# A change to a kernel

A Trainium2 kernel in raw Bass. Each change is traced through the code before it is run; then its result is given, and at the end why.

## The inputs

From the reference program:

~~~python
kernel_name = 'mk_gnn_preln_d2_gnn_r8_460af6'
~~~

The reference program's inputs, by name, type and shape:

~~~text
x: float32 [1250, 512]
src: int32 [21250]
dst: int32 [21250]
node_vec1: float32 [1250, 1]
L0_gnn_f_w1: float32 [64, 16]
L0_gnn_f_b1: float32 [16]
L0_gnn_f_w2: float32 [16, 16]
L0_gnn_f_b2: float32 [16]
L0_gnn_s1_w: float32 [4, 16, 512]
L0_gnn_s1_b: float32 [4, 512]
L0_gnn_b1_w: float32 [4, 16, 512]
L0_gnn_b1_b: float32 [4, 512]
L0_gnn_wq: float32 [4, 512, 512]
L0_gnn_bq: float32 [4, 512]
L0_gnn_wk: float32 [4, 512, 512]
L0_gnn_bk: float32 [4, 512]
L0_gnn_wv: float32 [4, 512, 512]
L0_gnn_bv: float32 [4, 512]
L0_gnn_wo: float32 [4, 512, 512]
L0_gnn_bo: float32 [4, 512]
L0_gnn_s2_w: float32 [4, 16, 512]
L0_gnn_s2_b: float32 [4, 512]
L0_gnn_b2_w: float32 [4, 16, 512]
L0_gnn_b2_b: float32 [4, 512]
L0_gnn_m_w1: float32 [4, 512, 512]
L0_gnn_m_b1: float32 [4, 512]
L0_gnn_m_w2: float32 [4, 512, 512]
L0_gnn_m_b2: float32 [4, 512]
L1_gnn_W1: float32 [512, 512]
L1_gnn_b1: float32 [512]
L1_gnn_W2: float32 [512, 512]
L1_gnn_b2: float32 [512]
~~~

## The kernel

This version passes the check below. Parts that the changes do not touch are left out, as marked.

~~~python
from contextlib import ExitStack
import concourse.bass as bass
from concourse import mybir
ALU = mybir.AluOpType
ACT = mybir.ActivationFunctionType
F32 = mybir.dt.float32
F32R = mybir.dt.float32r
F16 = mybir.dt.float16
BF16 = mybir.dt.bfloat16
I32 = mybir.dt.int32
AX_X = mybir.AxisListType.X
N = 1250
D = 512
E = 21250
L = 4
# ... lines 16 to 19 left out
T = 125
NT = N // T
W = 2 * T
NC = NT // 2
KD = D // 128
# ... lines 25 to 27 left out
KC = 96
# ... lines 29 to 31 left out
BIG = 1e38
# ... lines 33 to 36 left out
AHEAD = 1
AHEAD_OF = "sb y yT yTp zC v_e ct ct_t ct_e bst_out bmask bdone ttr Te zB k_e Tp cnt_out q_st qg wa vt".split()
LOW_ROWS = 112
def build(nc, x, src, dst, node_vec1, f_w1, f_b1, f_w2, f_b2, s1_w, s1_b, b1_w, b1_b, wq, bq, wk, bk, wv, bv,
          wo, bo, s2_w, s2_b, b2_w, b2_b, m_w1, m_b1, m_w2, m_b2, g_W1, g_b1, g_W2, g_b2, out):
    counts_dram = nc.dram_tensor("counts_scratch", [N, N], F32, kind="Internal").ap()
    q_dram = nc.dram_tensor("q_scratch", [NC, 128, KD * W], F32, kind="Internal").ap()
    bias_dram = nc.dram_tensor("edge_bias_scratch", [N, N], F32, kind="Internal").ap()
    with ExitStack() as ctx:
        at = [(nc.sbuf_base + 31) // 32 * 32]
        def place(name, shape, dt, where):
            return nc.alloc_sbuf_tensor_at(name, shape, dt, offset=where)
# ... lines 49 to 61 left out
        r_kv = region(2 * 4 * KD * N + 2 * 4 * NT * D)
# ... lines 63 to 66 left out
        xn = pbuf[:, 0:2 * D].rearrange("p (u d) -> p u d", u=2)
# ... lines 68 to 70 left out
        wa = place("wa", [128, 3, 2, KD, D], F32R, r_pt)
# ... lines 72 to 74 left out
        r_wm = region(4 * 3 * KD * D)
        wm = place("wm", [128, 3, KD, D], F32, r_wm)
        WO = wm[:, 0]
        wa_raw = place("wa_raw", [128, 3, KD, D], F32, r_kv)
# ... lines 79 to 87 left out
        qg = place("qg", [128, 2, KD, W], F32R, r_qg)
        yT = place("yT", [128, 2, KD, W], F32R, r_qg)
        qc = sb("qc", [128, KD, W])
        condS = sb("condS", [KC, N], F32R)
        condc = sb("condc", [KC, W], F32R)
        ident = sb("ident", [128, 128])
        cols = sb("cols", [128, 3 * L * KD + KD])
# ... lines 95 to 103 left out
        ztmp = sb("ztmp", [T, 2, D])
# ... lines 105 to 109 left out
        dis = sb("dis", [T, NT])
# ... lines 111 to 113 left out
        def packer(start, end):
            cur = [start]
            def pack(name, shape, dt=F32):
                here = cur[0]
                n = 1
                for k in shape[1:]:
                    n *= k
                cur[0] += (n * (2 if dt in (F16, BF16) else 4) + 31) // 32 * 32
                assert cur[0] <= end + 31, (name, cur[0] - start)
                return place(name, shape, dt, here)
            return pack
        kv_end = r_kv + 2 * 4 * (KD * N + NT * D)
        late = packer(r_kv, kv_end)
        counts = late("counts", [T, NT, N])
        disb = late("disb", [128, N])
        aggT = late("aggT", [128, KD, N])
        ones = late("ones", [T, 128])
        hs = place("hs", [T, NT, D], F32, r_wm)
        W2 = place("W2", [128, KD, D], F32, r_pt + 2 * 4 * KD * D)
# ... lines 133 to 139 stand in the diff
        oh_src = early("oh_src", [T, QUAD, N], BF16)
        oh_dst = early("oh_dst", [T, QUAD, T + 1], BF16)
        iota16 = early("iota16", [T, N], F16)
        iota_i = early("iota_i", [T, N], I32)
        zeros16 = early("zeros16", [T, D], BF16)
        edge_i = early("edge_i", [128, 4, T], I32)
        edge_f = early("edge_f", [128, 4, T])
        edgeT = early("edgeT", [T, 2, ECP])
        nb = early("nb", [2 * NFREQ, N])
# ... lines 149 to 161 stand in the diff
        fw2 = early("fw2", [C, C])
        fb = early("fb", [C, 2])
        freq_i = early("freq_i", [2 * NFREQ, 1], I32)
        freq = early("freq", [2 * NFREQ, 1])
        offs = early("offs", [2 * NFREQ, 1])
        brow = early("brow", [3 * L * KD + KD, 128])
        low_i = early("low_i", [128, NT + 1], I32)
        low = early("low", [128, NT + 1])
        mm_ = early("mm_", [128, 2, 6])
        cand = early("cand", [128, 2, 2 * NT])
        rel = early("rel", [128, 2, 2 * NT])
        red = early("red", [2 * NT, 1])
        rtab = early("rtab", [1, 6 * NT])
        tab = early("tab", [1, 3 * NT], I32)
        tab0 = early("tab0", [1, NT], I32)
        ps = ctx.enter_context(nc.psum_tensor("ps", [128, 8, 512], F32))
        psf = ps[:, :, :].rearrange("p b n -> p (b n)")
        ps_S = psf[0:T, 0:N]
# ... lines 180 to 182 left out
        ps_q = ps[:, 6:8, :]
        s = {}
        for name in ("x_ld edge_ld small_ld brow_ld ident consts edge_f edge_t edgeT brow_t cols emb_u emb_r emb_f emb emb_h "
                     "h1 cond_mm condT rm rel cand cand_t red red_t tab prefix tabi onehot oh_used ct_mm ct ct_t ct_e "
                     "i_st bmax bln bmask bdone bst_out cnt_out condS0 condS lnhi lnS onesr "
                     "bn stats lnv r0 nw xn sb ysc y yTp yT condc condc_used "
                     "ldA ldLN ldO ldM q_mm q_e k_mm k_e v_mm v_e "
                     "S ttr exp dmx rden P Tp Te PV oT wo_mm zt zB st0 st1 qg qgh q_st q_ld khi vt vhi Thi wa_hi wa wm_hi wmS yThi hhi hraw ldG "
                     "h_mm h_e o_mm zct zC "
                     "g_cnt g_x g_xz g_A g_dg g_diag g_bc g_disb g_hs_mm g_hs g_ag g_agd g_agT g_ft g_fin g_fz g_out z0 settled").split():
# ... lines 193 to 196 left out
        def settled(eng):
            eng.sem_inc(s["settled"], 1)
        @block.sync
        def _(sp):
# ... lines 201 to 204 left out
            sp.dma_start(nb[:, :], node_vec1.rearrange("n a -> a n").to_broadcast([2 * NFREQ, N])).then_inc(s["small_ld"], 16)
# ... lines 206 to 209 left out
            for i, b in enumerate((bq, bk, m_b1)):
                sp.dma_start(brow[i * L * KD:(i + 1) * L * KD, :], b.rearrange("l (k p) -> (l k) p", p=128)).then_inc(s["brow_ld"], 16)
            sp.dma_start(brow[3 * L * KD:3 * L * KD + KD, :], g_b1.rearrange("(k p) -> k p", p=128)).then_inc(s["brow_ld"], 16)
            for t in range(NT):
                sp.dma_start(z[:, t, :], x[t * T:(t + 1) * T, :]).then_inc(s["x_ld"], 16)
            def load_w(slot, w, name):
                sp.dma_start(slot, w.rearrange("(k p) n -> p k n", p=128)).then_inc(s[name], 16)
# ... lines 217 to 220 left out
            def load_attn(l, to):
                load_w(to[:, 0], lay(wv, l), "ldA")
                load_w(to[:, 1], lay(wk, l), "ldA")
                load_w(to[:, 2], lay(wq, l), "ldA")
                sp.dma_start(bvb[:, :], row(bv, l).to_broadcast([T, D])).then_inc(s["ldA"], 16)
# ... lines 226 to 231 left out
            def load_o(l):
                load_w(WO, lay(wo, l), "ldO")
                sp.dma_start(bob[:, :], row(bo, l).to_broadcast([T, D])).then_inc(s["ldO"], 16)
            def load_m(l):
                load_w(wm[:, 1], lay(m_w1, l), "ldM")
                load_w(wm[:, 2], lay(m_w2, l), "ldM")
                sp.dma_start(b2b[:, :], row(m_b2, l).to_broadcast([T, D])).then_inc(s["ldM"], 16)
# ... lines 239 to 244 left out
                return q_dram[c] if isinstance(c, int) else q_dram[bass.ds(c, 1)].rearrange("a p n -> (a p) n")
            qc_flat = qc[:, :, :].rearrange("p k n -> p (k n)")
# ... lines 247 to 255 stand in the diff
                sp.dma_start(by_tile[0][:, :, bass.ds(t * T, T)], cblk[:, :, :]).then_inc(s["cnt_out"], 16)
# ... lines 257 to 262 stand in the diff
                    sp.dma_start(q_view(c), qc_flat).then_inc(s["q_st"], 16)
                sp.wait_ge(s["q_mm"], KD * NC * (l + 1))
                settled(sp)
                for u in range(2):
                    load_bias(0, u)
                sp.wait_ge(s["q_st"], AHEAD + 16 * NC * (l + 1))
                settled(sp)
                sp.dma_start(qc_flat, q_view(0)).then_inc(s["q_ld"], 16)
                sp.wait_ge(s["lnS"], 2 * l + 1)
                settled(sp)
                load_ln(l, s2_w, s2_b, b2_w, b2_b)
                with sp.Fori(0, NC - 1) as g:
                    G = l * NC + g
                    sp.wait_ge(s["qg"], AHEAD + H * (G + 1))
                    sp.dma_start(qc_flat, q_view(g + 1)).then_inc(s["q_ld"], 16)
                    for u in range(2):
                        sp.wait_ge(s["ttr"], AHEAD + (UNITS * G + UNITS - 1 + u))
                        load_bias(g + 1, u)
                sp.wait_ge(s["lnS"], 2 * l + 2)
                settled(sp)
                if not last:
                    load_ln(l + 1, s1_w, s1_b, b1_w, b1_b)
                sp.wait_ge(s["PV"], H * NC * (l + 1))
                settled(sp)
# ... lines 287 to 295 stand in the diff
                    load_o(l + 1)
                sp.wait_ge(s["zC"], AHEAD + (2 * NC * (l + 1)))
# ... lines 298 to 316 stand in the diff
            sp.wait_ge(s["g_out"], 16 * NT)
        @block.gpsimd
        def _(pool):
# ... lines 320 to 326 left out
            g.iota(iota_i[:, :], pattern=[[1, N]], base=0, channel_multiplier=0).then_inc(s["consts"], 1)
# ... lines 328 to 349 left out
            pool.wait_ge(s["consts"], 12)
            g.memset(condS[:, :].bitcast(F32), 0.0).then_inc(s["consts"], 1)
# ... lines 352 to 360 stand in the diff
                settled(pool)
                g.tensor_tensor(wa[:, i, 1], raw[:, i], wa[:, i, 0].bitcast(F32), ALU.subtract).then_inc(s["wa"], 1)
            pool.wait_ge(s["emb_h"], len(COLS))
# ... lines 364 to 381 stand in the diff
                settled(pool)
                g.tensor_copy(lnS[:, :, :], lnw[:, :, :]).then_inc(s["lnhi"], 1)
                pool.wait_ge(s["lnhi"], i + 1)
                settled(pool)
                q = slice(32, 32 + C + 1)
                g.tensor_tensor(lnS[q, :, :], lnw[q, :, :], lnS[q, :, :].bitcast(F32), ALU.subtract).then_inc(s["lnS"], 1)
                pool.wait_ge(s["lnS"], i + 1)
                settled(pool)
            def cond_chunk(f, c):
# ... lines 391 to 396 stand in the diff
                g.tensor_copy(qg[:, 0, h, :], qc[:, h, :]).then_inc(s["qgh"], 1)
                pool.wait_ge(s["qgh"], H * G + h + 1)
                settled(pool)
                g.tensor_tensor(qg[:, 1, h, :], qc[:, h, :], qg[:, 0, h, :].bitcast(F32), ALU.subtract).then_inc(s["qg"], 1)
            def v_split(l, c):
                for u in range(2):
                    i = 2 * (l * NC + c) + u
                    pool.wait_ge(s["vt"], AHEAD + i + 1)
                    settled(pool)
                    vh = V[:, 0, bass.ds(2 * c + u, 1), :].rearrange("p a d -> p (a d)")
                    vl = V[:, 1, bass.ds(2 * c + u, 1), :].rearrange("p a d -> p (a d)")
# ... lines 408 to 417 stand in the diff
                v_split(l, NC - 1)
                pool.wait_ge(s["v_mm"], NC * (l + 1))
                settled(pool)
                for h in range(H):
                    q_head(l * NC, h)
                with pool.Fori(0, NC - 1) as g_:
                    G = l * NC + g_
                    for h in range(H):
                        pool.wait_ge(s["S"], UNITS * G + 2 * h + 2)
                        q_head(G + 1, h)
# ... lines 428 to 435 stand in the diff
        def _(act):
            sc = nc.scalar
# ... lines 438 to 442 left out
            sc.activation(h1T[:, :], psf[0:C, 0:N], ACT.Silu, bias=fb[:, 0:1]).then_inc(s["h1"], 1)
# ... lines 444 to 452 left out
            for t in range(NT):
                sc.activation(z[:, t, :], z[:, t, :], ACT.Relu, bias=dis_b[:, t:t + 1], scale=dis[:, t:t + 1]).then_inc(s["z0"], 1)
            with act.Fori(0, NT) as t:
                act.wait_ge(s["ct_mm"], t + 1)
                act.wait_ge(s["ct_t"], AHEAD + 3 * t)
                sc.activation(ct, ps_S, ACT.Copy, accum_out=deg[:, bass.ds(t, 1)]).then_inc(s["ct"], 1)
                act.wait_ge(s["cnt_out"], AHEAD + 16 * t)
                act.wait_ge(s["bmask"], AHEAD + t)
                for p, (a, b) in enumerate(PIECES):
                    act.wait_ge(s["ct_t"], AHEAD + (t * 3 + p + 1))
                    sc.activation(cblk[:, a:b, :], ps_T[0:T, p, 0:(b - a) * T].rearrange("p (t n) -> p t n", n=T),
                                  ACT.Copy).then_inc(s["ct_e"], 1)
                act.wait_ge(s["bmax"], t + 1)
                sc.activation(blk_ln[:, :, :], blk_max[:, :, :], ACT.Ln).then_inc(s["bln"], 1)
            def rsqrt0(f):
                act.wait_ge(s["stats"], f + 1)
                sc.activation(lnv[:, :], mv[:, :, 1], ACT.Ln, bias=eps[:, :]).then_inc(s["lnv"], 1)
                act.wait_ge(s["lnv"], f + 1)
                sc.activation(r0[:, :], lnv[:, :], ACT.Exp, scale=-0.5).then_inc(s["r0"], 1)
            def yT_out(f):
                act.wait_ge(s["yTp"], AHEAD + f + 1)
                sc.activation(yT[:, 0].rearrange("p (a k) n -> p a (k n)", a=2), ps_yT[:, :, 0:2 * W], ACT.Copy).then_inc(s["yThi"], 1)
            def q_out(l, c):
                act.wait_ge(s["q_st"], AHEAD + 16 * (l * NC + c))
                act.wait_ge(s["qg"], AHEAD + H * NC * l)
                for j in range(KD):
                    act.wait_ge(s["q_mm"], KD * (l * NC + c) + (j | 1) + 1)
                    sc.activation(qc[:, j, :], ps_q[:, j // 2, (j % 2) * W:(j % 2 + 1) * W], ACT.Identity,
                                  bias=cols[:, bass.ds(l * KD + j, 1)], scale=SCALE).then_inc(s["q_e"], 1)
            def k_out(l, c):
                for j in range(KD):
                    act.wait_ge(s["k_mm"], KD * (l * NC + c) + (j | 1) + 1)
                    sc.activation(kT[:, 0, j, bass.ds(c * W, W)], ps_yT[:, j // 2, (j % 2) * W:(j % 2 + 1) * W], ACT.Identity,
                                  bias=cols[:, bass.ds(l * KD + (L * KD + j), 1)]).then_inc(s["khi"], 1)
            def h_out(l, c):
                for j in range(KD):
                    act.wait_ge(s["h_mm"], KD * (l * NC + c) + (j | 1) + 1)
                    for o, name in ((hT[:, 0, j, :], "hhi"), (qc[:, j, :], "hraw")):
                        sc.activation(o, ps_q[:, j // 2, (j % 2) * W:(j % 2 + 1) * W], ACT.Relu,
                                      bias=cols[:, bass.ds(2 * L * KD + l * KD + j, 1)]).then_inc(s[name], 1)
# ... lines 493 to 497 left out
            def exp_unit(U, u):
                act.wait_ge(s["ttr"], AHEAD + U + 1)
                if u is not None:
# ... lines 501 to 507 left out
            def attn_out(G, h):
                act.wait_ge(s["PV"], H * G + h + 1)
                sc.activation(outTg[:, h, :], ps_q[:, h % 2, 0:W], ACT.Copy).then_inc(s["oT"], 1)
            def attn_group(G, last):
                for k in range(UNITS):
                    h, u = k // 2, k % 2
                    turn_out(UNITS * G + k, h, u)
                    if k + 2 < UNITS or not last:
                        exp_unit(UNITS * G + k + 2, u)
# ... lines 517 to 525 stand in the diff
                    q_out(l, c)
                    k_out(l, c)
                yT_out(f + NC - 1)
# ... lines 529 to 532 left out
                with act.Fori(0, NC - 1) as g_:
                    attn_group(l * NC + g_, False)
                attn_group(l * NC + NC - 1, True)
# ... lines 536 to 553 stand in the diff
                    rsqrt0(fg + c + 1)
            for j in range(KD):
                act.wait_ge(s["g_agd"], j + 1)
                sc.activation(aggT[:, j, :], aggT[:, j, :], ACT.Relu,
                              bias=cols[:, 3 * L * KD + j:3 * L * KD + j + 1]).then_inc(s["g_agT"], 1)
        @block.vector
        def _(dve):
# ... lines 561 to 568 left out
            v.tensor_scalar(freq[:, :], freq_i[:, :], 1.0 / 16, None, ALU.mult).then_inc(s["prefix"], 1)
            dve.wait_ge(s["prefix"], 2)
            dve.wait_ge(s["small_ld"], 16 * 5)
            v.tensor_scalar(ph[:, :], nb[:, :], freq[:, 0:1], offs[:, 0:1], ALU.mult, ALU.add).then_inc(s["emb_u"], 1)
            dve.wait_ge(s["emb_u"], 1)
            v.tensor_scalar(phr[:, :], ph[:, :], MAGIC, -MAGIC, ALU.add, ALU.add).then_inc(s["emb_r"], 1)
# ... lines 575 to 577 left out
            for hf, r in ((0, 128), (1, EC - 128)):
                v.tensor_reduce(mm_[0:r, hf, 0:1], edge_f[0:r, 2 + hf, :], AX_X, ALU.max)
                v.tensor_reduce(mm_[0:r, hf, 1:2], edge_f[0:r, 2 + hf, :], AX_X, ALU.min)
                v.tensor_scalar(mm_[0:r, hf, 4:5], low[0:r, NT:NT + 1], -1.0, float(ECP - 128 * hf), ALU.mult, ALU.add)
                e = v.tensor_scalar(mm_[0:r, hf, 5:6], low[0:r, NT:NT + 1], float(1 + 128 * hf), None, ALU.add)
            e.then_inc(s["rm"], 1)
            dve.wait_ge(s["rm"], 1)
            for hf, r in ((0, 128), (1, EC - 128)):
                v.tensor_scalar(mm_[0:r, hf, 2:3], mm_[0:r, hf, 1:2], float(-T), None, ALU.add)
# ... lines 587 to 589 left out
            for hf, r in ((0, 128), (1, EC - 128)):
                e = v.scalar_tensor_tensor(out=rel[0:r, hf, 0:NT], in0=low[0:r, 0:NT], scalar=mm_[0:r, hf, 2:3],
                                           in1=rel[0:r, hf, NT:2 * NT], op0=ALU.is_gt, op1=ALU.mult)
            e.then_inc(s["rel"], 1)
            dve.wait_ge(s["rel"], 2)
            for hf, r in ((0, 128), (1, EC - 128)):
                v.tensor_scalar(cand[0:r, hf, 0:NT], rel[0:r, hf, 0:NT], mm_[0:r, hf, 4:5], None, ALU.mult)
                e = v.tensor_scalar(cand[0:r, hf, NT:2 * NT], rel[0:r, hf, 0:NT], mm_[0:r, hf, 5:6], None, ALU.mult)
# ... lines 598 to 602 left out
            v.tensor_copy(cols[:, L * KD:], ps[:, 6, L * KD:3 * L * KD + KD]).then_inc(s["cols"], 1)
# ... lines 604 to 628 left out
            v.tensor_copy(condS[32:32 + C + 1, :], condT[:, :]).then_inc(s["condS0"], 1)
            dve.wait_ge(s["condS0"], 1)
            v.tensor_tensor(condS[64:64 + C + 1, :], condT[:, :], condS[0:C + 1, :].bitcast(F32), ALU.subtract).then_inc(s["condS"], 1)
# ... lines 632 to 640 left out
            v.scalar_tensor_tensor(out=dis_a[:, :], in0=mv_all[:, :, 1], scalar=EPS, in1=dis0[:, :], op0=ALU.add,
                                   op1=ALU.mult).then_inc(s["i_st"], 1)
            dve.wait_ge(s["i_st"], 5)
            v.tensor_tensor(dis_b[:, :], dis_a[:, :], dis0[:, :], ALU.mult).then_inc(s["i_st"], 1)
            dve.wait_ge(s["i_st"], 6)
            v.tensor_scalar(dis_a[:, :], dis_b[:, :], -0.5, 1.5, ALU.mult, ALU.add).then_inc(s["i_st"], 1)
            dve.wait_ge(s["i_st"], 7)
            v.tensor_tensor(dis[:, :], dis_a[:, :], dis0[:, :], ALU.mult).then_inc(s["i_st"], 1)
            dve.wait_ge(s["i_st"], 8)
            v.scalar_tensor_tensor(out=dis_b[:, :], in0=mv_all[:, :, 0], scalar=-1.0, in1=dis[:, :], op0=ALU.mult,
                                   op1=ALU.mult).then_inc(s["i_st"], 1)
            with dve.Fori(0, NT) as t:
# ... lines 653 to 655 left out
                with dve.Fori(0, quads) as i:
                    used = dve.snap((before + i) * QUAD)
                    chunk0 = dve.snap((first + i * QUAD).with_bounds(min_val=0, max_val=ECP - QUAD))
                    for b in range(QUAD):
# ... lines 660 to 662 left out
                        v.tensor_scalar(oh_src[:, b, :], iota16[:, :], edgeT[:, 0, bass.ds(chunk0 + b, 1)], None,
                                        ALU.is_equal).then_inc(s["onehot"], 1)
            def front_stats(f, c):
                for u in range(2):
                    e = v.bn_stats(stats[:, u, :], tile_of(c, u))
                e.then_inc(s["bn"], 1)
                dve.wait_ge(s["bn"], f + 1)
                settled(dve)
                for u in range(2):
                    e = v.bn_aggr(mv[:, u, :], stats[:, u, :])
                e.then_inc(s["stats"], 1)
# ... lines 674 to 676 left out
            def front_norm(f, c):
                dve.wait_ge(s["r0"], f + 1)
                dve.wait_ge(s["stats"], f + 1)
                v.scalar_tensor_tensor(out=nt_a[:, :], in0=mv[:, :, 1], scalar=EPS, in1=r0[:, :], op0=ALU.add,
                                       op1=ALU.mult).then_inc(s["nw"], 1)
                dve.wait_ge(s["nw"], 4 * f + 1)
                v.tensor_tensor(nt_b[:, :], nt_a[:, :], r0[:, :], ALU.mult).then_inc(s["nw"], 1)
                dve.wait_ge(s["nw"], 4 * f + 2)
                v.tensor_scalar(nt_c[:, :], nt_b[:, :], -0.5, 1.5, ALU.mult, ALU.add).then_inc(s["nw"], 1)
                dve.wait_ge(s["nw"], 4 * f + 3)
                v.tensor_tensor(rstd[:, :], nt_c[:, :], r0[:, :], ALU.mult).then_inc(s["nw"], 1)
                dve.wait_ge(s["nw"], 4 * f + 4)
                for u in range(2):
                    e = v.tensor_scalar(xn[:, u, :], tile_of(c, u), mv[:, u, 0:1], rstd[:, u:u + 1], ALU.subtract, ALU.mult)
                e.then_inc(s["xn"], 1)
            def front_mod(f):
                dve.wait_ge(s["sb"], AHEAD + f + 1)
                dve.wait_ge(s["xn"], f + 1)
                dve.wait_ge(s["yTp"], AHEAD + f)
                for u in range(2):
                    e = v.scalar_tensor_tensor(out=y[:, u, :], in0=ps_sb[:, u, 0, :], scalar=1.0, in1=xn[:, u, :],
                                               op0=ALU.add, op1=ALU.mult)
                e.then_inc(s["ysc"], 1)
                dve.wait_ge(s["ysc"], f + 1)
                for u in range(2):
                    e = v.tensor_tensor(y[:, u, :], y[:, u, :], ps_sb[:, u, 1, :], ALU.add)
                e.then_inc(s["y"], 1)
            def yT_low(f):
                dve.wait_ge(s["yThi"], f + 1)
                v.tensor_tensor(yT[:, 1].rearrange("p (a k) n -> p a (k n)", a=2), ps_yT[:, :, 0:2 * W],
                                yT[:, 0].bitcast(F32).rearrange("p (a k) n -> p a (k n)", a=2), ALU.subtract).then_inc(s["yT"], 1)
            def h_low(l, c):
                for j in range(KD):
                    dve.wait_ge(s["hraw"], KD * (l * NC + c) + j + 1)
                    v.tensor_tensor(hT[:, 1, j, :], qc[:, j, :], hT[:, 0, j, :].bitcast(F32), ALU.subtract).then_inc(s["h_e"], 1)
# ... lines 712 to 721 left out
            def v_out(l, c):
                dve.wait_ge(s["ldA"], 64 * (l + 1))
                dve.wait_ge(s["v_mm"], l * NC + c + 1)
                dve.wait_ge(s["v_e"], AHEAD + 2 * (l * NC + c))
                for u in range(2):
                    v.tensor_tensor(ztmp[:, u, :], ps_q[0:T, u, :], bvb[:, :], ALU.add).then_inc(s["vt"], 1)
            def score_max(G, U, u, first):
# ... lines 729 to 732 left out
                settled(dve)
                v.tensor_tensor_reduce(out=P[:, u, :], in0=ps_S, in1=bt[:, u, :], scale=-1.0, scalar=FLOOR,
                                       op0=ALU.add, op1=ALU.min, accum_out=nmx[:, u:u + 1]).then_inc(s["ttr"], 1)
            def normalise(U, u):
# ... lines 737 to 741 left out
                v.tensor_scalar(P[:, u, :], P[:, u, :], rden[:, u:u + 1], None, ALU.mult).then_inc(s["P"], 1)
# ... lines 743 to 748 left out
            def attn_add(l, g_):
                dve.wait_ge(s["ldO"], 32 * (l + 1))
                G = l * NC + g_
                for u in range(2):
                    dve.wait_ge(s["wo_mm"], 2 * G + u + 1)
                    v.tensor_tensor(ztmp[:, u, :], ps_q[0:T, u, :], bob[:, :], ALU.add).then_inc(s["zt"], 1)
                for u in range(2):
                    dve.wait_ge(s["zt"], 2 * G + u + 1)
                    v.tensor_tensor(tile_of(g_, u), tile_of(g_, u), ztmp[:, u, :], ALU.add).then_inc(s["zB"], 1)
            def mlp_add(l, c):
                dve.wait_ge(s["ldM"], 48 * (l + 1))
                a = l * NC + c
                for u in range(2):
                    dve.wait_ge(s["o_mm"], 2 * a + u + 1)
                    v.tensor_tensor(ztmp[:, u, :], ps_q[0:T, u, :], b2b[:, :], ALU.add).then_inc(s["zct"], 1)
                for u in range(2):
                    dve.wait_ge(s["zct"], 2 * a + u + 1)
                    v.tensor_tensor(tile_of(c, u), tile_of(c, u), ztmp[:, u, :], ALU.add).then_inc(s["zC"], 1)
            def attn_chunk(l, g_, last):
                G = l * NC + g_
                for k in range(UNITS):
                    n = k + 2
                    if n < UNITS or not last:
                        score_max(G + n // UNITS, UNITS * G + n, n % 2, False)
                    turn_low(UNITS * G + k, k // 2, k % 2)
# ... lines 774 to 787 stand in the diff
                    front_norm(f + c + 1, c + 1)
                    k_out(l, c)
                    front_mod(f + c + 1)
                    v_out(l, c)
                yT_low(f + NC - 1)
# ... lines 793 to 797 left out
                with dve.Fori(0, NC - 1) as g_:
# ... lines 799 to 802 left out
                f2 = 2 * NC * l + NC
                front_stats(f2, 0)
                front_norm(f2, 0)
                front_mod(f2)
                split_m(l, 0)
                split_m(l, 1)
                with dve.Fori(0, NC - 1) as c:
                    yT_low(f2 + c)
                    front_stats(f2 + c + 1, c + 1)
                    front_norm(f2 + c + 1, c + 1)
                    h_low(l, c)
# ... lines 814 to 821 stand in the diff
            dve.wait_ge(s["g_dg"], 4)
            v.tensor_tensor(dis_a[:, :], dis_a[:, :], dis0[:, :], ALU.mult).then_inc(s["g_dg"], 1)
            dve.wait_ge(s["g_dg"], 5)
            v.tensor_scalar(dis_b[:, :], dis_a[:, :], -0.5, 1.5, ALU.mult, ALU.add).then_inc(s["g_dg"], 1)
# ... lines 826 to 832 stand in the diff
            dve.wait_ge(s["g_cnt"], 16 * NT)
# ... lines 834 to 859 stand in the diff
            for j in range(KD):
                dve.wait_ge(s["g_ag"], j + 1)
                o = 1536 * (j % 2)
                v.tensor_tensor(aggT[:, j, :], psf[:, o:o + N], disb[:, :], ALU.mult).then_inc(s["g_agd"], 1)
            for t in range(NT):
                dve.wait_ge(s["g_hs_mm"], NT + t + 1)
                v.tensor_scalar(hs[:, t, :], ps_q[0:T, t % 2, :], dis[:, t:t + 1], None, ALU.mult).then_inc(s["g_hs"], 1)
            for t in range(NT):
                dve.wait_ge(s["g_ft"], t + 1)
                v.scalar_tensor_tensor(out=ztmp[:, t % 2, :], in0=ps[0:T, t % 2, :], scalar=dis[:, t:t + 1], in1=bvb[:, :],
                                       op0=ALU.mult, op1=ALU.add).then_inc(s["g_fin"], 1)
                dve.wait_ge(s["g_fin"], t + 1)
                v.tensor_tensor(z[:, t, :], z[:, t, :], ztmp[:, t % 2, :], ALU.add).then_inc(s["g_fz"], 1)
        @block.tensor
        def _(pe):
# ... lines 875 to 884 left out
            nb_ = 3 * L * KD + KD
# ... lines 886 to 904 left out
            with pe.Fori(0, NT) as t:
# ... lines 906 to 922 left out
                pe.wait_ge(s["ct_e"], AHEAD + 3 * t)
                for p, (a, b) in enumerate(PIECES):
                    for m in range(a, b):
                        e = turn(ps_T[0:T, p, (m - a) * T:(m - a + 1) * T], ct[:, m * T:(m + 1) * T], ident[0:T, 0:T])
                    e.then_inc(s["ct_t"], 1)
# ... lines 928 to 931 left out
            def scale_bias(f, i):
                pe.wait_ge(s["condc"], f + 1)
                pe.wait_ge(s["lnS"], i + 1)
                pe.wait_ge(s["y"], AHEAD + f)
                for u in range(2):
                    for a in range(2):
                        e = mm(ps_sb[:, u, a, :], condc[:, u * T:(u + 1) * T], lnS[:, a, :], start=True, stop=True)
                e.then_inc(s["sb"], 1)
            def turn_y(f, k_e=None):
                pe.wait_ge(s["y"], AHEAD + f + 1)
                pe.wait_ge(s["yT"], AHEAD + f)
                if k_e is not None:
                    pe.wait_ge(s["k_e"], AHEAD + k_e)
                for k in range(KD):
                    for u in range(2):
                        o = (k % 2) * W + u * T
                        e = turn(ps_yT[:, k // 2, o:o + T], y[:, u, k * 128:(k + 1) * 128], ident[0:T, 0:T])
                e.then_inc(s["yTp"], 1)
# ... lines 950 to 955 left out
            def nodes(u, lhs, w):
                for k in range(KD):
                    e = product(ps_q[0:T, u, :], lambda i: lhs[:, i, k, u * T:(u + 1) * T], lambda i: w[:, i, k, :],
                                k == 0, k == KD - 1)
                return e
            def project(l, c, more):
                a, f = l * NC + c, 2 * NC * l + c
                pe.wait_ge(s["yT"], AHEAD + f + 1)
                pe.wait_ge(s["wa"], AHEAD + 3 * (l + 1))
                pe.wait_ge(s["vt"], AHEAD + 2 * a)
                features(ps_q, WQ, yT, "q_mm")
                features(ps_yT, WK, yT, "k_mm")
                if more:
                    scale_bias(f + 1, 2 * l)
                pe.wait_ge(s["q_e"], KD * (a + 1))
                for u in range(2):
                    e = nodes(u, yT, WV)
# ... lines 973 to 992 stand in the diff
                for a, b in COLS:
                    e = product(psf[0:T, a:b], lambda i: qg[:, i, h, u * T:(u + 1) * T], lambda i: kT[:, i, h, a:b], True, True)
# ... lines 995 to 1002 left out
            def attend(G, h, part):
# ... lines 1004 to 1010 left out
                for m in ms:
                    e = product(ps_q[:, h % 2, 0:W], lambda i: V[:, i, m, h * DH:(h + 1) * DH], lambda i: PT[:, h % 2, i, m, :],
# ... lines 1013 to 1015 left out
            def attn_group(l, g_, last):
                G = l * NC + g_
                for k in range(UNITS):
                    n = k + 2
                    if n < UNITS or not last:
# ... lines 1021 to 1026 left out
                pe.wait_ge(s["ldO"], 32 * (l + 1))
                for u in range(2):
# ... lines 1029 to 1040 stand in the diff
                pe.wait_ge(s["k_e"], AHEAD + KD * NC * (l + 1))
                pe.wait_ge(s["v_e"], AHEAD + 2 * NC * (l + 1))
                for u in range(2):
                    scores(l * NC, UNITS * NC * l + u, 0, u)
                with pe.Fori(0, NC - 1) as g_:
# ... lines 1046 to 1049 left out
                scale_bias(2 * NC * l + NC, 2 * l + 1)
                turn_y(2 * NC * l + NC)
# ... lines 1052 to 1068 stand in the diff
                e = mm(psf[:, a:b], ones[:, :], diags[:, a:b], start=True, stop=True)
            e.then_inc(s["g_bc"], 1)
            pe.wait_ge(s["g_disb"], 1)
            pe.wait_ge(s["g_A"], 1)
            pe.wait_ge(s["g_hs"], NT)
            for j in range(KD):
# ... lines 1075 to 1077 left out
                for a, b in COLS:
                    for m in range(NT):
                        e = mm(psf[:, o + a:o + b], hs[:, m, j * 128:(j + 1) * 128], counts[:, m, a:b],
# ... lines 1081 to 1084 left out
            for t in range(NT):
                if t >= 2:
                    pe.wait_ge(s["g_hs"], NT + t - 1)
                for k in range(KD):
                    e = mm(ps_q[0:T, t % 2, :], aggT[:, k, t * T:(t + 1) * T], W2[:, k, :], start=(k == 0), stop=(k == KD - 1))
                e.then_inc(s["g_hs_mm"], 1)
            pe.wait_ge(s["g_hs"], 2 * NT)
            for t in range(NT):
                if t >= 2:
                    pe.wait_ge(s["g_fin"], t - 1)
                for m in range(NT):
                    e = mm(ps[0:T, t % 2, :], counts[:, m, t * T:(t + 1) * T], hs[:, m, :], start=(m == 0), stop=(m == NT - 1))
# ... lines 1097 to 1101 left out
def kernel(**inputs):
# ... lines 1103 to 1112 left out
    args.append(nc.dram_tensor("out_0_dram", (N, D), F32, kind="ExternalOutput").ap())
# ... lines 1114 to 1116 left out
~~~

## The check

Each version is built for the chip and then run in the instruction-level simulator with its race detector on. The run must end, and the outputs must be finite and agree with the reference within bounds. A version can fail by a data race, a semaphore race, a deadlock, NaN or inf, wrong values, a read of memory that it has not written, or a refusal by the build. The simulator fills memory that was never written with NaN and refuses most reads of bytes that still belong to an earlier tile.

## Change 1, to the kernel above

~~~diff
--- before.py
+++ after.py
@@ -133,7 +133,7 @@
         late2 = packer(r_bt, r_bt + 2 * 4 * N)
         diags = late2("diags", [T, N])
         xs = late2("xs", [T, 2, D])
-        early = packer(r_kv, kv_end)
+        early = packer(r_kv, kv_end - (4 * N + 24))
         early2 = packer(r_bt, r_bt + 2 * 4 * N)
         embT = early2("embT", [2 * NFREQ, N])
         h1T = early("h1T", [C, N])
@@ -149,13 +149,14 @@
         ph = early("ph", [2 * NFREQ, N])
         phr = early("phr", [2 * NFREQ, N])
         condT = early("condT", [C + 1, N])
-        cblk = early("cblk", [T, NT, T])
-        blk_max = early("blk_max", [T, NT, T])
-        blk_ln = early("blk_ln", [T, NT, T])
-        blk_bias = early("blk_bias", [T, NT, T])
+        cblk = place("cblk", [T, NT, T], F32, kv_end - (4 * N + 24))
+        early4 = packer(r_wm, r_wm + 4 * 3 * KD * D)
+        blk_max = early4("blk_max", [T, NT, T])
+        blk_mask = early4("blk_mask", [T, NT, T])
+        blk_ln = early4("blk_ln", [T, NT, T])
+        blk_bias = early4("blk_bias", [T, NT, T])
         ct = pbuf[:, 0:N]
         early3 = packer(r_qg, r_qg + 2 * 4 * KD * W)
-        blk_mask = early3("blk_mask", [T, NT, T])
         stats_all = early3("stats_all", [T, NT, 6])
         mv_all = early3("mv_all", [T, NT, 2])
         fw1 = early("fw1", [2 * NFREQ, C])
@@ -247,9 +248,6 @@
             load_attn(0, wm)
             sp.wait_ge(s["consts"], 14)
             load_ln(0, s1_w, s1_b, b1_w, b1_b)
-            sp.wait_ge(s["wa"], AHEAD + 3)
-            load_o(0)
-            load_m(0)
             by_tile = [d.rearrange("(a p) m -> p a m", p=T) for d in (counts_dram, bias_dram)]
             with sp.Fori(0, NT) as t:
                 sp.wait_ge(s["ct_e"], AHEAD + 3 * (t + 1))
@@ -257,6 +255,11 @@
                 sp.wait_ge(s["bdone"], AHEAD + t + 1)
                 sp.dma_start(by_tile[1][:, :, bass.ds(t * T, T)], blk_bias[:, :, :]).then_inc(s["bst_out"], 16)
             sp.wait_ge(s["bst_out"], AHEAD + 16 * NT)
+            load_o(0)
+            load_m(0)
+            def load_x(c):
+                for u in range(2):
+                    sp.dma_start(xs[:, u, :], x[(2 * c + u) * T:(2 * c + u + 1) * T, :]).then_inc(s["g_x"], 16)
             def layer(l, last):
                 with sp.Fori(0, NC) as c:
                     sp.wait_ge(s["q_e"], KD * (l * NC + c + 1))
@@ -287,9 +290,9 @@
                 if not last:
                     load_attn(l + 1, wa_raw)
                 else:
-                    for i in range(3):
-                        load_w(wa_raw[:, i], g_W1, "ldA")
+                    load_w(wa_raw[:, 0], g_W1, "ldA")
                     sp.dma_start(bvb[:, :], g_b2.rearrange("(a n) -> a n", a=1).to_broadcast([T, D])).then_inc(s["ldA"], 16)
+                    load_x(0)
                 sp.wait_ge(s["zB"], AHEAD + (2 * NC * (l + 1)))
                 settled(sp)
                 if not last:
@@ -298,19 +301,17 @@
                 if not last:
                     load_m(l + 1)
                 else:
-                    sp.wait_ge(s["wa"], AHEAD + 3 * (L + 1))
+                    sp.wait_ge(s["wa"], AHEAD + 3 * L + 1)
                     load_w(W2[:, :, :], g_W2, "ldG")
-                    sp.wait_ge(s["cnt_out"], AHEAD + 16 * NT)
-                    for t in range(NT):
-                        sp.dma_start(counts[:, t, :], counts_dram[t * T:(t + 1) * T, :]).then_inc(s["g_cnt"], 16)
             with sp.Fori(0, L - 1) as l:
                 layer(l, False)
             layer(L - 1, True)
-            for c in range(NC):
-                if c:
-                    sp.wait_ge(s["g_xz"], c)
-                for u in range(2):
-                    sp.dma_start(xs[:, u, :], x[(2 * c + u) * T:(2 * c + u + 1) * T, :]).then_inc(s["g_x"], 16)
+            for c in range(1, NC):
+                sp.wait_ge(s["g_xz"], c)
+                load_x(c)
+            sp.wait_ge(s["cnt_out"], AHEAD + 16 * NT)
+            for t in range(NT):
+                sp.dma_start(counts[:, t, :], counts_dram[t * T:(t + 1) * T, :]).then_inc(s["g_cnt"], 16)
             for t in range(NT):
                 sp.wait_ge(s["g_fz"], t + 1)
                 sp.dma_start(out[t * T:(t + 1) * T, :], z[:, t, :]).then_inc(s["g_out"], 16)
@@ -352,9 +353,9 @@
             pool.wait_ge(s["consts"], 13)
             g.memset(lnS[:, :, :].bitcast(F32), 0.0).then_inc(s["consts"], 1)
             pool.wait_ge(s["consts"], 14)
-            def split_wa(raw, l, i):
+            def split_wa(raw, l, i, loads=64):
                 n = 3 * l + i
-                pool.wait_ge(s["ldA"], 64 * (l + 1))
+                pool.wait_ge(s["ldA"], 64 * l + loads)
                 settled(pool)
                 g.tensor_copy(wa[:, i, 0], raw[:, i]).then_inc(s["wa_hi"], 1)
                 pool.wait_ge(s["wa_hi"], n + 1)
@@ -364,18 +365,6 @@
             settled(pool)
             for i in range(3):
                 split_wa(wm, 0, i)
-            with pool.Fori(0, NT) as t:
-                pool.wait_ge(s["ct_e"], AHEAD + 3 * (t + 1))
-                settled(pool)
-                g.tensor_scalar(blk_max[:, :, :], cblk[:, :, :], 1.0, None, ALU.max).then_inc(s["bmax"], 1)
-                pool.wait_ge(s["bdone"], AHEAD + t)
-                settled(pool)
-                g.tensor_scalar(blk_mask[:, :, :], cblk[:, :, :], 0.0, -BIG, ALU.is_equal, ALU.mult).then_inc(s["bmask"], 1)
-                pool.wait_ge(s["bmask"], AHEAD + t + 1)
-                pool.wait_ge(s["bln"], t + 1)
-                pool.wait_ge(s["bst_out"], AHEAD + t * 16)
-                settled(pool)
-                g.tensor_tensor(blk_bias[:, :, :], blk_mask[:, :, :], blk_ln[:, :, :], ALU.add).then_inc(s["bdone"], 1)
             def split_ln(i):
                 pool.wait_ge(s["ldLN"], 192 * (i + 1))
                 pool.wait_ge(s["sb"], AHEAD + NC * i)
@@ -391,6 +380,21 @@
                 pool.wait_ge(s["sb"], AHEAD + f)
                 settled(pool)
                 g.tensor_copy(condc[:, :], condS[:, bass.ds(c * W, W)].bitcast(F32)).then_inc(s["condc"], 1)
+            pool.wait_ge(s["condS"], 1)
+            split_ln(0)
+            cond_chunk(0, 0)
+            with pool.Fori(0, NT) as t:
+                pool.wait_ge(s["ct_e"], AHEAD + 3 * (t + 1))
+                settled(pool)
+                g.tensor_scalar(blk_max[:, :, :], cblk[:, :, :], 1.0, None, ALU.max).then_inc(s["bmax"], 1)
+                pool.wait_ge(s["bdone"], AHEAD + t)
+                settled(pool)
+                g.tensor_scalar(blk_mask[:, :, :], cblk[:, :, :], 0.0, -BIG, ALU.is_equal, ALU.mult).then_inc(s["bmask"], 1)
+                pool.wait_ge(s["bmask"], AHEAD + t + 1)
+                pool.wait_ge(s["bln"], t + 1)
+                pool.wait_ge(s["bst_out"], AHEAD + t * 16)
+                settled(pool)
+                g.tensor_tensor(blk_bias[:, :, :], blk_mask[:, :, :], blk_ln[:, :, :], ALU.add).then_inc(s["bdone"], 1)
             def q_head(G, h):
                 pool.wait_ge(s["q_ld"], 16 * (G + 1))
                 settled(pool)
@@ -408,10 +412,7 @@
                     g.tensor_copy(vh, ztmp[:, u, :]).then_inc(s["vhi"], 1)
                     pool.wait_ge(s["vhi"], i + 1)
                     g.tensor_tensor(vl, ztmp[:, u, :], vh.bitcast(F32), ALU.subtract).then_inc(s["v_e"], 1)
-            pool.wait_ge(s["condS"], 1)
-            with pool.Fori(0, L) as l:
-                split_ln(2 * l)
-                cond_chunk(2 * NC * l, 0)
+            def layer(l, last):
                 with pool.Fori(0, NC - 1) as c:
                     cond_chunk(2 * NC * l + c + 1, c + 1)
                     v_split(l, c)
@@ -428,8 +429,15 @@
                 split_ln(2 * l + 1)
                 for c in range(NC):
                     cond_chunk(2 * NC * l + NC + c, c)
-                    if c >= 2:
-                        split_wa(wa_raw, l + 1, c - 2)
+                    if c >= 2 and not (last and c > 2):
+                        split_wa(wa_raw, l + 1, c - 2, 32 if last else 64)
+                if not last:
+                    split_ln(2 * l + 2)
+                    cond_chunk(2 * NC * (l + 1), 0)
+            pool.wait_ge(s["cnt_out"], AHEAD + 16 * NT)
+            with pool.Fori(0, L - 1) as l:
+                layer(l, False)
+            layer(L - 1, True)
             pool.wait_ge(s["zC"], AHEAD + 2 * NC * L)
             g.memset(ones[:, :], 1.0).then_inc(s["onesr"], 1)
         @block.scalar
@@ -517,9 +525,8 @@
                     if u == 1 and h >= 1:
                         attn_out(G, h - 1)
                 attn_out(G, H - 1)
-            with act.Fori(0, L) as l:
+            def layer(l):
                 f = 2 * NC * l
-                rsqrt0(f)
                 with act.Fori(0, NC - 1) as c:
                     yT_out(f + c)
                     rsqrt0(f + c + 1)
@@ -536,18 +543,18 @@
                 f2 = 2 * NC * l + NC
                 rsqrt0(f2)
                 split_m(l)
-                with act.Fori(0, NC - 1) as c:
+                with act.Fori(0, NC) as c:
                     yT_out(f2 + c)
                     rsqrt0(f2 + c + 1)
                     h_out(l, c)
-                yT_out(f2 + NC - 1)
-                h_out(l, NC - 1)
+            rsqrt0(0)
+            with act.Fori(0, L) as l:
+                layer(l)
             fg = 2 * NC * L
             act.wait_ge(s["g_dg"], 1)
             sc.activation(dis_a[:, :], dis_b[:, :], ACT.Ln).then_inc(s["g_dg"], 1)
             act.wait_ge(s["g_dg"], 2)
             sc.activation(dis0[:, :], dis_a[:, :], ACT.Exp, scale=-0.5).then_inc(s["g_dg"], 1)
-            rsqrt0(fg)
             for c in range(NC):
                 yT_out(fg + c)
                 if c + 1 < NC:
@@ -774,14 +781,20 @@
                     if n < UNITS or not last:
                         normalise(UNITS * G + n, n % 2)
                 attn_add(l, g_)
-            dve.wait_ge(s["z0"], NT)
-            dve.wait_ge(s["ct_t"], AHEAD + 3 * NT)
-            with dve.Fori(0, L) as l:
+            def front_relu(c):
+                f = 2 * NC * L + c
+                dve.wait_ge(s["g_x"], 32 * (c + 1))
+                v.tensor_tensor(z[:, 2 * c:2 * c + 2, :], z[:, 2 * c:2 * c + 2, :], xs[:, :, :], ALU.add).then_inc(s["g_xz"], 1)
+                dve.wait_ge(s["g_xz"], c + 1)
+                front_stats(f, c)
+                front_norm(f, c)
+                dve.wait_ge(s["xn"], f + 1)
+                dve.wait_ge(s["yTp"], AHEAD + f)
+                v.tensor_scalar(y, xn, 0.0, None, ALU.max).then_inc(s["y"], 1)
+            def layer(l, last):
                 f = 2 * NC * l
                 dve.wait_ge(s["zC"], AHEAD + f)
-                front_stats(f, 0)
-                front_norm(f, 0)
-                front_mod(f)
+                settled(dve)
                 with dve.Fori(0, NC - 1) as c:
                     yT_low(f + c)
                     front_stats(f + c + 1, c + 1)
@@ -814,8 +827,24 @@
                     front_mod(f2 + c + 1)
                     mlp_add(l, c)
                 yT_low(f2 + NC - 1)
-                h_low(l, NC - 1)
+                dve.wait_ge(s["zC"], AHEAD + f + 2 * (NC - 1))
+                if last:
+                    front_relu(0)
+                    h_low(l, NC - 1)
+                else:
+                    front_stats(f2 + NC, 0)
+                    front_norm(f2 + NC, 0)
+                    h_low(l, NC - 1)
+                    front_mod(f2 + NC)
                 mlp_add(l, NC - 1)
+            dve.wait_ge(s["z0"], NT)
+            dve.wait_ge(s["ct_t"], AHEAD + 3 * NT)
+            front_stats(0, 0)
+            front_norm(0, 0)
+            front_mod(0)
+            with dve.Fori(0, L - 1) as l:
+                layer(l, False)
+            layer(L - 1, True)
             v.tensor_scalar(dis_b[:, :], deg[:, :], 1.0, None, ALU.add).then_inc(s["g_dg"], 1)
             dve.wait_ge(s["g_dg"], 3)
             v.tensor_tensor(dis_a[:, :], dis_b[:, :], dis0[:, :], ALU.mult).then_inc(s["g_dg"], 1)
@@ -826,7 +855,17 @@
             dve.wait_ge(s["g_dg"], 6)
             v.tensor_tensor(dis[:, :], dis_b[:, :], dis0[:, :], ALU.mult).then_inc(s["g_dg"], 1)
             dve.wait_ge(s["g_dg"], 7)
-            dve.wait_ge(s["wa"], AHEAD + 3 * (L + 1))
+            fg = 2 * NC * L
+            dve.wait_ge(s["zC"], AHEAD + fg)
+            for c in range(NC):
+                yT_low(fg + c)
+                if c + 1 < NC:
+                    front_relu(c + 1)
+                for u in range(2):
+                    dve.wait_ge(s["g_hs_mm"], 2 * c + u + 1)
+                    v.tensor_scalar(hs[:, 2 * c + u, :], ps_q[0:T, u, :], dis[:, 2 * c + u:2 * c + u + 1], None,
+                                    ALU.mult).then_inc(s["g_hs"], 1)
+            dve.wait_ge(s["wa"], AHEAD + 3 * L + 1)
             for t in range(NT):
                 e = v.tensor_scalar(diags[:, t * T:(t + 1) * T], ident[0:T, 0:T], dis[:, t:t + 1], None, ALU.mult)
             e.then_inc(s["g_diag"], 1)
@@ -834,26 +873,6 @@
             for t in range(NT):
                 e = v.tensor_tensor(counts[:, t, t * T:(t + 1) * T], counts[:, t, t * T:(t + 1) * T], ident[0:T, 0:T], ALU.add)
             e.then_inc(s["g_A"], 1)
-            fg = 2 * NC * L
-            dve.wait_ge(s["zC"], AHEAD + fg)
-            def front_relu(c):
-                dve.wait_ge(s["g_x"], 32 * (c + 1))
-                v.tensor_tensor(z[:, 2 * c:2 * c + 2, :], z[:, 2 * c:2 * c + 2, :], xs[:, :, :], ALU.add).then_inc(s["g_xz"], 1)
-                dve.wait_ge(s["g_xz"], c + 1)
-                front_stats(fg + c, c)
-                front_norm(fg + c, c)
-                dve.wait_ge(s["xn"], fg + c + 1)
-                dve.wait_ge(s["yTp"], AHEAD + fg + c)
-                v.tensor_scalar(y, xn, 0.0, None, ALU.max).then_inc(s["y"], 1)
-            front_relu(0)
-            for c in range(NC):
-                yT_low(fg + c)
-                if c + 1 < NC:
-                    front_relu(c + 1)
-                for u in range(2):
-                    dve.wait_ge(s["g_hs_mm"], 2 * c + u + 1)
-                    v.tensor_scalar(hs[:, 2 * c + u, :], ps_q[0:T, u, :], dis[:, 2 * c + u:2 * c + u + 1], None,
-                                    ALU.mult).then_inc(s["g_hs"], 1)
             dve.wait_ge(s["g_bc"], 1)
             v.tensor_copy(disb[:, :], psf[:, 0:N]).then_inc(s["g_disb"], 1)
             dve.wait_ge(s["g_disb"], 1)
@@ -973,20 +992,19 @@
                 e.then_inc(s["v_mm"], 1)
                 if more:
                     turn_y(f + 1, KD * (a + 1))
-            def mlp(l, c, more):
+            def mlp(l, c, next_norm):
                 a, f = l * NC + c, 2 * NC * l + NC + c
                 pe.wait_ge(s["yT"], AHEAD + f + 1)
                 pe.wait_ge(s["wmS"], 2 * l + 1)
                 pe.wait_ge(s["zC"], AHEAD + 2 * a)
                 features(ps_q, wmS[:, 0], yT, "h_mm")
-                if more:
-                    scale_bias(f + 1, 2 * l + 1)
+                if next_norm is not None:
+                    scale_bias(f + 1, next_norm)
                 pe.wait_ge(s["h_e"], KD * (a + 1))
                 pe.wait_ge(s["wmS"], 2 * l + 2)
                 for u in range(2):
                     nodes(u, hT, wmS[:, 1]).then_inc(s["o_mm"], 1)
-                if more:
-                    turn_y(f + 1)
+                turn_y(f + 1)
             def scores(G, U, h, u):
                 pe.wait_ge(s["qg"], AHEAD + (H * G + h + 1))
                 pe.wait_ge(s["ttr"], AHEAD + U)
@@ -1029,12 +1047,9 @@
                     for k in range(KD):
                         e = mm(ps_q[0:T, u, :], outTg[:, k, u * T:(u + 1) * T], WO[:, k, :], start=(k == 0), stop=(k == KD - 1))
                     e.then_inc(s["wo_mm"], 1)
-            pe.wait_ge(s["ct_e"], AHEAD + 3 * NT)
-            with pe.Fori(0, L) as l:
-                scale_bias(2 * NC * l, 2 * l)
+            def layer(l, last):
                 pe.wait_ge(s["zC"], AHEAD + 2 * NC * l)
                 settled(pe)
-                turn_y(2 * NC * l)
                 with pe.Fori(0, NC - 1) as c:
                     project(l, c, True)
                 project(l, NC - 1, False)
@@ -1052,17 +1067,24 @@
                 pe.wait_ge(s["zB"], AHEAD + 2 * NC * (l + 1))
                 settled(pe)
                 with pe.Fori(0, NC - 1) as c:
-                    mlp(l, c, True)
-                mlp(l, NC - 1, False)
+                    mlp(l, c, 2 * l + 1)
+                mlp(l, NC - 1, None if last else 2 * l + 2)
+            pe.wait_ge(s["ct_e"], AHEAD + 3 * NT)
+            scale_bias(0, 0)
+            turn_y(0)
+            with pe.Fori(0, L - 1) as l:
+                layer(l, False)
+            layer(L - 1, True)
             fg = 2 * NC * L
-            pe.wait_ge(s["wa"], AHEAD + 3 * (L + 1))
+            pe.wait_ge(s["wa"], AHEAD + 3 * L + 1)
             pe.wait_ge(s["zC"], AHEAD + 2 * NC * L)
             for c in range(NC):
-                turn_y(fg + c)
                 pe.wait_ge(s["yT"], AHEAD + fg + c + 1)
                 pe.wait_ge(s["g_hs"], 2 * c)
                 for u in range(2):
                     nodes(u, yT, WV).then_inc(s["g_hs_mm"], 1)
+                if c + 1 < NC:
+                    turn_y(fg + c + 1)
             pe.wait_ge(s["g_diag"], 1)
             pe.wait_ge(s["onesr"], 1)
             for a, b in COLS:
~~~

### Trace

1. Hunks in order.
 - Layout: `early` shortened by 4*1250+24 = 5024 bytes, `cblk` pinned at `kv_end - 5024`, and `blk_max/blk_mask/blk_ln/blk_bias` moved to `r_wm`.
 - SP: `load_o(0)`/`load_m(0)` moved after the `bst_out` wait. The last layer loads one `g_W1` copy and `load_x(0)`. The `counts` load moves behind the `xs` loads.
 - Pool: `loads` argument. First `split_ln`/`cond_chunk` before the count loop. New `cnt_out` wait. Last layer peeled with one weight split.
 - Act: `rsqrt0` shifted across layers, and MLP loop now NC trips.
 - DVE: next norm's stats, norm and mod inside the last MLP chunk, `front_relu` hoisted, last layer peeled.
 - PE: `mlp` takes `next_norm` and always turns the next y. Last layer peeled, final loop reordered.

2. Space. The kv region is 8*(4*1250 + 10*512) = 80960 bytes. `cblk` is 10*125*4 = 5000 bytes at 75936, ending at 80936. Each block tile packs to 5024, so four take 20096 of the 24576 bytes of `r_wm`. The `early` pack loses 5024 bytes of end but also four 5024-byte tiles, so its headroom grows. The late pack there is 50016 + 5024 + 20000 + 512 = 75552. All fit.

3. `r_wm` now holds the block tiles. Does a write hit raw `wm` before `split_wa(wm, 0, i)` has read it? Pool issues the three splits before its count loop. `blk_max` (0..5000) and `blk_mask` are Pool writes behind Pool reads of the same partitions, and Pool's own waits on `wa_hi` and, in `split_ln(0)`, on `lnhi` and `lnS` come between. `blk_ln` (10048..15048, inside `wm[:, 1]`) is written by Act after `bmax`, whose increment follows the splits on every core. Closed by `act.wait_ge(s["bmax"], t + 1)`.

4. Does `load_o(0)` into `wm[:, 0]` overtake the last use? SP waits `bst_out >= AHEAD + 160`, all ten bias stores. Store t follows `bdone`, which follows `bln` and `bmask`. So `blk_max` (read by Ln), `blk_mask`, `blk_ln` and `blk_bias` are all spent. The removed `wa` wait is implied, since `bdone` comes from Pool after the splits.

5. `cblk` lies in the end of the kv region, where the V tiles appear to lie. Pool writes V in `v_split`. The new `pool.wait_ge(s["cnt_out"], AHEAD + 16 * NT)` orders that after all ten count stores, and Pool's own reads of `cblk` precede. The exact offset of V is left out. `kT` writers start after the count loop: Act by its own order, DVE after `ct_t >= AHEAD + 3*NT`.

6. Does Pool's early `split_ln(0)` block? It needs `condS` 1, `ldLN` 192 and `sb >= AHEAD + 0`. SP issues `load_ln(0, ...)` before its count loop, and DVE writes `condS` before its own. Neither needs Pool's count loop in the printed lines. No cycle.

7. Layer boundary, l = 0, NC = 5: f2 = 5, last chunk f = 9, next norm number 10. PE: `mlp(0, 4, 2)` issues `h_mm`, then `scale_bias(10, 2)`, needing condc 11, lnS 3, y >= AHEAD + 10.
 - Pool: after cond_chunk(9, 4) and wa splits at c = 2, 3, 4, `split_ln(2)` waits `ldLN` 576 and sb >= AHEAD + 10, which numbers 0..9 supply. SP loads the third set after `lnS` 2.
 - DVE: `yT_low(9)`, own wait zC >= AHEAD + 8 (four chunks done), `front_stats(10, 0)`, `front_norm(10, 0)`, `h_low(0, 4)`, `front_mod(10)`.
 - Act at c = 4: `yT_out(9)`, `rsqrt0(10)` after stats 11, then `h_out(0, 4)`.
 DVE's norm needs r0 11, which Act gives before `h_out`. PE's nodes need h_e, which `h_low` gives before `front_mod` waits for sb. The chain has no cycle.

8. Next `turn_y(10)` writes `ps_yT`, with yT >= AHEAD + 10 proving the earlier readers done. Act's `yT_out(10)` overwrites `yT` only after `yTp` 11. PE issued that transpose behind the chunk's features, and the TensorE page says matmuls complete in program order. Closed.

9. Sequence numbers at layer 1: DVE starts directly with `yT_low(10)` then `front_stats(11, 1)`; Act with `yT_out(10)`, `rsqrt0(11)`; Pool with `cond_chunk(11, 1)`; PE with project(1, 0), `scale_bias(11, 2)`, `turn_y(11)`. No number is skipped or repeated.

10. Last layer, l = 3: fg = 40. `ldA` reaches 256 through four attention loads. One `g_W1` load plus `bvb` adds 32. Pool waits 64*4 + 32 = 288, full count of both. It splits only i = 0, so wa reaches 3*4 + 1 = 13 plus AHEAD, matching every changed `wa` wait. The final products read `WV`, which fits `wa[:, 0]`, the slot filled by `wv`. `W2` starts at `r_pt` + 16384, exactly past `wa[:, 0]`.

11. `load_x(0)` now lands during the MLP at `r_bt` + 5024..9120. Bias tiles there are finished: PV 20*H/5 groups imply every `ttr`. Could `hT` or `wmS` share `r_bt`? Their placements are left out, and nothing printed puts them there. `g_x` 32 is the full count for two DMAs. SP overwrites `xs` only after `g_xz`.

12. `front_relu(0)` in the last layer adds to z tiles 0 and 1, whose MLP adds are complete by `zC >= AHEAD + 30 + 8`. It writes y after yTp >= AHEAD + 40. Act supplies r0 41 by its fifth trip, `rsqrt0(40)`. PE's `mlp(3, 4, None)` skips the scale and turns 40 after y 41. `h_low` follows on DVE, and Act's `h_out` follows `rsqrt0(40)`. PE waits h_e before that turn, while DVE does not wait for the turn before `h_low`. No cycle.

13. Final loop: PE does nodes(c), then `turn_y(41 + c)`. DVE does `yT_low`, `front_relu(c + 1)`, then `hs`. For c = 0, Act gives r0 42 after `yT_out(40)`. y 42 is written after yTp 41, and the PE turn follows. `hs` in `r_wm` is written after all zC, so wm users are finished. `g_dg` values 1..7 keep their order, and `dis` is ready before `hs`.

14. `counts` overwrites `wa_raw` and kT/V bytes. SP has passed the zC wait, `wa >= AHEAD + 13` and `cnt_out`. DVE adds the identity after `g_cnt`; its `diags` (0..5000) miss `xs`. DVE reaches that wait after all five `front_relu` calls, which release SP. `ones` at 75040 misses `counts`.

15. Peeled layers pass plain integers to helpers. `bass.ds` with integers is already used for `NC - 1`. Some DVE and PE helper lines are left out, so their handling of an integer l is not visible.

16. The riskiest new access is the early `xs` load into `r_bt`, closed for the bias tiles by SP's `PV` wait, with the unseen placement of `hT` as residue. The block tiles in `r_wm` close through Pool's own waits, `bmax` and `bst_out`. No printed line yields a fault, so the forecast is a pass.

Verdict before the run: it passes the check (chance of passing: 80 in 100).

### Result

The version passed the check.

## Why change 1 passed

A near version failed with a data race:

~~~text
RaceCondition: Single-core race (core 0)
WRITE(yT_67) without proper synchronization with prior op READ(blk_mask_118) which is Pool instruction #60, but this WRITE is only synchronized with Pool instructions through #58.
Prior Instruction I-661 :  PL TensorTensor out=[dt.float32@blk_bias_117_set:[[1250, 125], [1, 1250]]] in=[dt.float32@blk_mask_118_set:[[1250, 125], [1, 1250]], dt.float32@blk_ln_116_set:[[1250, 125], [1, 1250]]] op=AluOpType.add  update:S[bdone]++1
[cut]
~~~

From that version to this one:

~~~diff
--- before.py
+++ after.py
@@ -134,5 +134,5 @@
         diags = late2("diags", [T, N])
         xs = late2("xs", [T, 2, D])
-        early = packer(r_kv, kv_end)
+        early = packer(r_kv, kv_end - (4 * N + 24))
         early2 = packer(r_bt, r_bt + 2 * 4 * N)
         embT = early2("embT", [2 * NFREQ, N])
@@ -150,11 +150,12 @@
         phr = early("phr", [2 * NFREQ, N])
         condT = early("condT", [C + 1, N])
-        cblk = early("cblk", [T, NT, T])
-        blk_max = early("blk_max", [T, NT, T])
-        blk_ln = early("blk_ln", [T, NT, T])
-        blk_bias = early("blk_bias", [T, NT, T])
+        cblk = place("cblk", [T, NT, T], F32, kv_end - (4 * N + 24))
+        early4 = packer(r_wm, r_wm + 4 * 3 * KD * D)
+        blk_max = early4("blk_max", [T, NT, T])
+        blk_mask = early4("blk_mask", [T, NT, T])
+        blk_ln = early4("blk_ln", [T, NT, T])
+        blk_bias = early4("blk_bias", [T, NT, T])
         ct = pbuf[:, 0:N]
         early3 = packer(r_qg, r_qg + 2 * 4 * KD * W)
-        blk_mask = early3("blk_mask", [T, NT, T])
         stats_all = early3("stats_all", [T, NT, 6])
         mv_all = early3("mv_all", [T, NT, 2])
@@ -248,7 +249,4 @@
             sp.wait_ge(s["consts"], 14)
             load_ln(0, s1_w, s1_b, b1_w, b1_b)
-            sp.wait_ge(s["wa"], AHEAD + 3)
-            load_o(0)
-            load_m(0)
             by_tile = [d.rearrange("(a p) m -> p a m", p=T) for d in (counts_dram, bias_dram)]
             with sp.Fori(0, NT) as t:
@@ -258,4 +256,6 @@
                 sp.dma_start(by_tile[1][:, :, bass.ds(t * T, T)], blk_bias[:, :, :]).then_inc(s["bst_out"], 16)
             sp.wait_ge(s["bst_out"], AHEAD + 16 * NT)
+            load_o(0)
+            load_m(0)
             def load_x(c):
                 for u in range(2):
@@ -435,4 +435,5 @@
                     split_ln(2 * l + 2)
                     cond_chunk(2 * NC * (l + 1), 0)
+            pool.wait_ge(s["cnt_out"], AHEAD + 16 * NT)
             with pool.Fori(0, L - 1) as l:
                 layer(l, False)
~~~

`cond_chunk(0, 0)` and `split_ln(0)` now run before Pool's count loop. In the kernel before the change they stood behind it. There the first `condc` led to `sb`, `y`, `yTp` and the first write of `yT`, so this chain also proved the last mask read finished. After the move it proves nothing about that loop.

The near version kept `blk_mask` in `early3`, at `r_qg`, where `yT` lies. Its message names the pair: a write of `yT` against the read of `blk_mask` by Pool #60, the add that raises `bdone`, while the writer is synchronized only through #58. The writer is cut off and is likely the ACT instruction in `yT_out(0)`.

This version places all four block tiles in `r_wm`. Their next printed overwriter is the DMA in `load_o(0)` or `load_m(0)`, now behind `sp.wait_ge(s["bst_out"], AHEAD + 16 * NT)`. Each bias store follows `bdone`, so that wait covers the mask's last read.

The rule comes from the message: two accesses to shared bytes from different engines, at least one of them a write, need a semaphore chain that covers the earlier one. The Trainium skill agrees, since engines synchronize only through semaphores. The near fault's effect on a chip is not run.

The trace in hindsight. The forecast was right. Steps 3 and 4 decided it: Pool's own waits, `bmax` and `bst_out` order the tiles in `r_wm`. Step 6 examined the early `split_ln(0)` only for a cycle, and no step named the order lost between the mask and `yT`, so the central hazard was closed without being identified.

Step 11 is false: "PV 20*H/5 groups". The wait is `H * NC * (l + 1)`, which is 20*H at l = 3.

Steps 5, 11 and 15 rested on left-out lines (V's offset, the placement of `hT` and `wmS`, helpers given an integer `l`). The pass settles for the simulator that none of these fails there. Step 16 ranked the `xs` load riskiest; the near run shows the mask's placement was fragile.

To carry over. When work is moved ahead of a loop on one engine, list every later write that was ordered behind that loop only through the moved work's semaphore, and check each buffer aliased with the loop's tiles.
